# Feed-forward Vector engine chain: incremental bound on the hidden maximum, and fewer waits among the small per-token scalars

A Trainium2 kernel in raw Bass, reviewed for correctness before it was run.

## The reference

~~~python
import numpy as np
import jax
import jax.numpy as jnp
def _softmax(x, axis=-1):
    return jax.nn.softmax(x, axis=axis)
def _gelu(x):
    return jax.nn.gelu(x, approximate=True)
def _silu(x):
    return jax.nn.silu(x)
def _sigmoid(x):
    return jax.nn.sigmoid(x)
def _layernorm(x, axis=-1, eps=1e-05):
    m = jnp.mean(x, axis=axis, keepdims=True)
    v = jnp.var(x, axis=axis, keepdims=True)
    return (x - m) / jnp.sqrt(v + eps)
def _scatter_add(tgt, idx, src, axis=0):
    return tgt.at[idx].add(src)
def _segment_sum(src, seg, n):
    return jax.ops.segment_sum(src, seg, n)
kernel_name = 'mk_xattn_ffn_d1_seqx_r2_350d89'
def setup_inputs(seed: int=0):
    np.random.seed(seed)
    _w = jnp.asarray
    def _rec_inputs():
        import jax
        import jax.numpy as jnp
        _rk = jax.random.key(seed)
        x = 7.22e-05 + 1 * jax.random.normal(jax.random.fold_in(_rk, 1), (16, 224, 512), jnp.float32)
        _lenS = 224 - jax.random.randint(jax.random.fold_in(_rk, 7), (16,), 0, max(1, 224 // 4) + 1, jnp.int32)
        _lenS2 = 750 - jax.random.randint(jax.random.fold_in(_rk, 8), (16,), 0, max(1, 750 // 4) + 1, jnp.int32)
        _ctx_768P = jax.random.normal(jax.random.fold_in(_rk, 11), (16, 16, 384), jnp.float32)
        _ctx_768c = jax.random.dirichlet(jax.random.fold_in(_rk, 511), 0.3 * jnp.ones((16,), jnp.float32), (16, 750))
        _ctx_768t = jnp.einsum('bsk,bkd->bsd', _ctx_768c, _ctx_768P)
        _ctx_768t = _ctx_768t * jax.lax.rsqrt(jnp.mean(jnp.square(_ctx_768t)) + 1e-12) * 0.953939
        ctx_768 = -0.000191848 + 0.999787 * (_ctx_768t + 0.3 * jax.random.normal(jax.random.fold_in(_rk, 611), (16, 750, 384), jnp.float32))
        return (x, ctx_768)
    x, ctx_768 = _rec_inputs()
    def _L0_xattn_setup():
        import jax, jax.numpy as jnp
        import numpy as np
        DIM_Q = 512
        DIM_KV = 384
        N_HEADS = 4
        def _split_heads(x):
            b, l, d = x.shape
            return x.reshape(b, l, N_HEADS, d // N_HEADS).transpose(0, 2, 1, 3)
        key = jax.random.key(seed)
        ks = jax.random.split(key, 7)
        b, lq, lkv = (4, 1024, 1024)
        q = jax.random.normal(ks[0], (b, lq, DIM_Q), dtype=jnp.float32)
        kv = jax.random.normal(ks[1], (b, lkv, DIM_KV), dtype=jnp.float32)
        s_q = 1.0 / np.sqrt(DIM_Q)
        s_kv = 1.0 / np.sqrt(DIM_KV)
        Wq = jax.random.normal(ks[2], (DIM_Q, DIM_Q), dtype=jnp.float32) * s_q
        Wk = jax.random.normal(ks[3], (DIM_Q, DIM_KV), dtype=jnp.float32) * s_kv
        Wv = jax.random.normal(ks[4], (DIM_Q, DIM_KV), dtype=jnp.float32) * s_kv
        Wo = jax.random.normal(ks[5], (DIM_Q, DIM_Q), dtype=jnp.float32) * s_q
        bo = jax.random.normal(ks[6], (DIM_Q,), dtype=jnp.float32) * 0.01
        return {'q': q, 'kv': kv, 'Wq': Wq, 'Wk': Wk, 'Wv': Wv, 'Wo': Wo, 'bo': bo}
    _L0_xattn_all = _L0_xattn_setup()
    _L0_xattn_in = {k: v for k, v in _L0_xattn_all.items() if k in ('Wq', 'Wk', 'Wv', 'Wo', 'bo')}
    del _L0_xattn_all
    def _L0_ffn_setup():
        import jax, jax.numpy as jnp
        import numpy as np
        EPS = 1e-05
        def act_quant(x):
            scale = 127.0 / jnp.clip(jnp.max(jnp.abs(x), axis=-1, keepdims=True), EPS, None)
            q = jnp.clip(jnp.round(x * scale), -128.0, 127.0) / scale
            return x + jax.lax.stop_gradient(q - x)
        def weight_quant(w):
            scale = 1.0 / jnp.clip(jnp.mean(jnp.abs(w)), EPS, None)
            q = jnp.clip(jnp.round(w * scale), -1.0, 1.0) / scale
            return w + jax.lax.stop_gradient(q - w)
        def bitlinear(x, w):
            return act_quant(x) @ weight_quant(w).T
        key = jax.random.key(seed)
        k1, k2, k3, k4 = jax.random.split(key, 4)
        H, I = (512, 2048)
        B, S = (4, 2048)
        init = 0.02
        x = jax.random.normal(k1, (B, S, H), dtype=jnp.float32)
        w_gate = jax.random.normal(k2, (I, H), dtype=jnp.float32) * init
        w_up = jax.random.normal(k3, (I, H), dtype=jnp.float32) * init
        w_down = jax.random.normal(k4, (H, I), dtype=jnp.float32) * init
        return {'x': x, 'w_gate': w_gate, 'w_up': w_up, 'w_down': w_down}
    _L0_ffn_all = _L0_ffn_setup()
    _L0_ffn_in = {k: v for k, v in _L0_ffn_all.items() if k in ('w_gate', 'w_up', 'w_down')}
    del _L0_ffn_all
    return {'x': x, 'ctx_768': ctx_768, 'L0_xattn_Wq': _L0_xattn_in['Wq'], 'L0_xattn_Wk': _L0_xattn_in['Wk'], 'L0_xattn_Wv': _L0_xattn_in['Wv'], 'L0_xattn_Wo': _L0_xattn_in['Wo'], 'L0_xattn_bo': _L0_xattn_in['bo'], 'L0_ffn_w_gate': _L0_ffn_in['w_gate'], 'L0_ffn_w_up': _L0_ffn_in['w_up'], 'L0_ffn_w_down': _L0_ffn_in['w_down']}
def reference(x, ctx_768, L0_xattn_Wq, L0_xattn_Wk, L0_xattn_Wv, L0_xattn_Wo, L0_xattn_bo, L0_ffn_w_gate, L0_ffn_w_up, L0_ffn_w_down):
    import jax
    import jax.numpy as jnp
    def _L0_xattn_ref(q, kv, Wq, Wk, Wv, Wo, bo):
        import jax, jax.numpy as jnp
        import numpy as np
        DIM_Q = 512
        DIM_KV = 384
        N_HEADS = 4
        def _split_heads(x):
            b, l, d = x.shape
            return x.reshape(b, l, N_HEADS, d // N_HEADS).transpose(0, 2, 1, 3)
        qp = q @ Wq.T
        kp = kv @ Wk.T
        vp = kv @ Wv.T
        qh, kh, vh = (_split_heads(qp), _split_heads(kp), _split_heads(vp))
        scale = (DIM_Q // N_HEADS) ** (-0.5)
        scores = jnp.einsum('bhqd,bhkd->bhqk', qh, kh) * scale
        attn = jax.nn.softmax(scores, axis=-1)
        ctx = jnp.einsum('bhqk,bhkd->bhqd', attn, vh)
        b, h, lq, hd = ctx.shape
        ctx = ctx.transpose(0, 2, 1, 3).reshape(b, lq, h * hd)
        return ctx @ Wo.T + bo
    def _L0_ffn_ref(x, w_gate, w_up, w_down):
        import jax, jax.numpy as jnp
        import numpy as np
        EPS = 1e-05
        def act_quant(x):
            scale = 127.0 / jnp.clip(jnp.max(jnp.abs(x), axis=-1, keepdims=True), EPS, None)
            q = jnp.clip(jnp.round(x * scale), -128.0, 127.0) / scale
            return x + jax.lax.stop_gradient(q - x)
        def weight_quant(w):
            scale = 1.0 / jnp.clip(jnp.mean(jnp.abs(w)), EPS, None)
            q = jnp.clip(jnp.round(w * scale), -1.0, 1.0) / scale
            return w + jax.lax.stop_gradient(q - w)
        def bitlinear(x, w):
            return act_quant(x) @ weight_quant(w).T
        g = bitlinear(x, w_gate)
        u = bitlinear(x, w_up)
        h = jnp.square(jax.nn.relu(g)) * u
        return bitlinear(h, w_down)
    x = x + _L0_xattn_ref(_layernorm(x, axis=-1), ctx_768, L0_xattn_Wq, L0_xattn_Wk, L0_xattn_Wv, L0_xattn_Wo, L0_xattn_bo)
    x = x + _L0_ffn_ref(_layernorm(x, axis=-1), L0_ffn_w_gate, L0_ffn_w_up, L0_ffn_w_down)
    return x
_drawn_inputs = setup_inputs
def setup_inputs(seed=0):
    import zlib
    import numpy as np
    out = dict(_drawn_inputs(seed))
    spreads = {}
    factors = {'L0_xattn_bo': 6.205}
    for name, (base, spread) in spreads.items():
        noise = np.random.default_rng([zlib.crc32(name.encode()), seed]).standard_normal(out[name].shape)
        drawn = base * np.exp(spread * noise) if base else spread * noise
        out[name] = jnp.asarray(drawn.astype(out[name].dtype))
    for name, factor in factors.items():
        out[name] = (out[name] * factor).astype(out[name].dtype)
    return out
~~~

## The kernel before

This version passed the check below.

Parts that the change does not touch are left out, as marked.

~~~python
import concourse.bass as bass
from concourse import mybir
from contextlib import ExitStack
fp32 = mybir.dt.float32
fp32r = mybir.dt.float32r
fp16 = mybir.dt.float16
bf16 = mybir.dt.bfloat16
int32 = mybir.dt.int32
int8 = mybir.dt.int8
ALU = mybir.AluOpType
ACT = mybir.ActivationFunctionType
AX = mybir.AxisListType
B, LQ, D = 16, 224, 512
LK, DC = 750, 384
H, HD = 4, 128
FF = 2048
TOK = B * LQ
QT, QR = 2, LQ // 2
KT, KR = 6, LK // 6
KD, KC = D // 128, DC // 128
BANK = 512
CA = 376
ATT_SCALE = float(HD) ** -0.5
LN_EPS = 1e-5
Q_EPS = 1e-5
QMAX = 127.0
ROUND = 1536.0
GUESS = 1597463007.0
NEWTON = 3
PIECE = 1024
PIECES = D * FF // 128 // PIECE
AT_ONCE = 4
HALF = 3 * PIECES // AT_ONCE
PIECE_AFTER = [5, 25, 28, 29]
assert 2 * HALF < B - 1 and AT_ONCE == len(PIECE_AFTER)
ORDER = [("S", 0, 0), ("S", 0, 1), ("V", 0), ("S", 1, 0), ("S", 1, 1), ("V", 1), ("V", 2),
# ... lines 37 to 40 left out
NEXT = ("K", "XT", "Q")
FIRST = [u for u in ORDER if u[0] in NEXT]
LAST = [u for u in ORDER if u[0] not in NEXT]
SPLIT = ("V", "T", "PV", "K", "XT", "Q")
UNITS = len(ORDER)
SPLITS = sum(u[0] in SPLIT for u in ORDER)
SLOTS = 4
VCHAIN = 6
PCHAIN = 4 * NEWTON - 1
# ... lines 50 to 68 left out
def attention(nc, x, kvT, wqT, wkT, wvT, woT, wffn, ident_d, x1_d, ternary, wmean):
    with ExitStack() as ctx:
        def sb(name, shape, dt=fp32):
            return ctx.enter_context(nc.sbuf_tensor("a_" + name, shape, dt))
        def sem(name):
            return ctx.enter_context(nc.semaphore("a_" + name))
# ... lines 75 to 114 left out
        psum = [ctx.enter_context(nc.psum_tensor(f"a_unit{i}", [128, 2 * BANK], fp32)) for i in range(SLOTS)]
# ... lines 116 to 141 left out
        x1_stored = sem("x1_stored")
        vchain = sem("vchain")
        pchain = sem("pchain")
        block = ctx.enter_context(nc.Block())
        WIDE = slice(BANK - CA, BANK - CA + LK)
        TR = slice(BANK - 3 * QR, BANK + 3 * QR)
# ... lines 148 to 206 left out
        def _(pool):
# ... lines 208 to 210 left out
            def newton(b):
                pool.wait_ge(guess_done, b + 1)
                for i in range(NEWTON):
                    steps = [lambda: nc.gpsimd.tensor_tensor(newt[:], rstd[:], rstd[:], ALU.mult),
                             lambda: nc.gpsimd.tensor_tensor(newt[:], newt[:], minus_half_var[:], ALU.mult),
                             lambda: nc.gpsimd.tensor_tensor(newt[:], newt[:], one_half[:], ALU.add),
                             lambda: nc.gpsimd.tensor_tensor(rstd[:], rstd[:], newt[:], ALU.mult)]
                    for k, step in enumerate(steps):
                        if 4 * i + k < PCHAIN:
# ... lines 220 to 223 left out
            def normalise(b, h, q):
                pool.wait_ge(rinv_done, head_tile(b, h, q))
                i = h * QT + q
                nc.gpsimd.tensor_tensor(probs[:, h % 2, q, :], probs[:, h % 2, q, :],
                                        rinv[:, i:i + 1].to_broadcast([QR, LK]), ALU.mult).then_inc(probs_done, 1)
            load_hi(0)
            nc.gpsimd.memset(one_half[:], 1.5).then_inc(one_half_set, 1)
# ... lines 231 to 292 left out
        def _(dve):
# ... lines 294 to 298 left out
            def layernorm_stats(b):
                done = [VCHAIN * b]
                def link(*instructions):
                    for ins in instructions:
                        ins.then_inc(vchain, 1)
                        done[0] = done[0] + 1
                    dve.wait_ge(vchain, done[0])
                dve.wait_ge(xln_in, 16 * b + 16)
                for q in range(QT):
                    nc.vector.bn_stats(stats[:, q, :], xln[:, q, :]).then_inc(vchain, 1)
                done[0] = done[0] + QT
                dve.wait_ge(vchain, done[0])
                nc.vector.memset(half[:], 0.0)
                link(*[nc.vector.bn_aggr(meanvar[:, q, :], stats[:, q, :]) for q in range(QT)])
                link(nc.vector.tensor_scalar(vare[:], meanvar[:, :, 1], LN_EPS, None, ALU.add))
                link(nc.vector.tensor_scalar(half[:].bitcast(int32), vare[:].bitcast(int32), 1, None,
                                             ALU.arith_shift_right))
                nc.vector.tensor_scalar(minus_half_var[:], vare[:], -0.5, None, ALU.mult)
                nc.vector.tensor_scalar(rstd[:].bitcast(int32), half[:].bitcast(int32), -1.0, GUESS,
                                        ALU.mult, ALU.add).then_inc(guess_done, 1)
            def split_kv(b):
                dve.wait_ge(kv_hi_in, 16 * b + 16)
# ... lines 321 to 323 left out
            def use_piece(b, k, pieces):
# ... lines 325 to 327 left out
                if pieces == "sum":
                    ins = nc.vector.tensor_reduce(sums[:, bass.ds(n, 1)], w, AX.X, ALU.add,
                                                  apply_absolute_value=True)
                else:
                    t = ternary[:, bass.ds(n, 1), :].rearrange("p a n -> p (a n)")
                    nc.vector.tensor_scalar(t, w, below_at[:, bass.ds(n, 1)], None, ALU.is_lt).then_inc(below_done, 1)
                    dve.wait_ge(below_done, n + 1)
                    ins = nc.vector.scalar_tensor_tensor(t, w, above_at[:, bass.ds(n, 1)], t,
                                                         ALU.is_gt, ALU.subtract)
                ins.then_inc(piece_used, 1)
            def weight_means():
                dve.wait_ge(allsums_done, 1)
                nc.vector.tensor_reduce(wmean[:], allsums[:, :].rearrange("p (m t) -> p m t", m=3), AX.X, ALU.add)\
                    .then_inc(wchain, 1)
                dve.wait_ge(wchain, 1)
                nc.vector.tensor_scalar(wmean[:], wmean[:], 1.0 / (D * FF), Q_EPS, ALU.mult, ALU.max)\
                    .then_inc(wchain, 1)
                dve.wait_ge(wchain, 2)
                for m in range(3):
                    at = slice(m * PIECES, (m + 1) * PIECES)
                    mean = wmean[:, m:m + 1].to_broadcast([128, PIECES])
                    nc.vector.tensor_scalar(above_at[:, at], mean, 0.5, None, ALU.mult).then_inc(wchain, 1)
                    nc.vector.tensor_scalar(below_at[:, at], mean, -0.5, None, ALU.mult).then_inc(wchain, 1)
                dve.wait_ge(wchain, 8)
            def layernorm_apply(b):
                dve.wait_ge(rstd_done, b + 1)
                for q in range(QT):
                    nc.vector.tensor_scalar(xln[:, q, :], xln[:, q, :], meanvar[:, q, 0:1], rstd[:, q:q + 1],
                                            ALU.subtract, ALU.mult).then_inc(xn_done, 1)
            def invert_sum(b, h, q):
                i = h * QT + q
                dve.wait_ge(exp_done, head_tile(b, h, q))
                nc.vector.reciprocal(rinv[:, i:i + 1], rowsum[:, i:i + 1]).then_inc(rinv_done, 1)
            def batch(units, b, last=False, pieces=None):
                for j, u in units:
# ... lines 363 to 367 left out
                    if u[0] == "S":
                        _, h, q = u
                        i = h * QT + q
                        dve.wait_ge(units_filled, units.filled(j))
                        nc.vector.tensor_reduce(negmax[:, i:i + 1], psum[slot][0:QR, WIDE], AX.X, ALU.max,
                                                negate=True).then_inc(max_done, 1)
                    elif u[0] == "O":
                        q = u[1]
                        dve.wait_ge(units_filled, units.filled(j))
# ... lines 377 to 380 left out
                    else:
                        src, hi, lo, factor = copied(slot, *u)
                        dve.wait_ge(hi_done, units.split(u))
                        if factor == 1.0:
                            ins = nc.vector.tensor_tensor(lo, src, hi.bitcast(fp32), ALU.subtract)
                        else:
                            ins = nc.vector.scalar_tensor_tensor(lo, src, factor, hi.bitcast(fp32),
                                                                 ALU.mult, ALU.subtract)
                        ins.then_inc(lo_done, 1)
                    if j >= 2 and units.order[j - 2][0] == "S":
                        invert_sum(b, *units.order[j - 2][1:])
# ... lines 392 to 408 left out
        def _(pe):
# ... lines 410 to 422 left out
                        for k in range(KC):
                            last = product(u[:, BANK - CA + lo_col:BANK - CA + lo_col + n],
                                           both(w_hi["K"], w_lo["K"], every, k, head),
                                           both(kv_hi, kv_lo, every, k, slice(lo_col, lo_col + n)),
                                           k == 0, k == KC - 1)
                if kind == "V":
                    for t in range(2):
                        rows = slice((2 * a[0] + t) * KR, (2 * a[0] + t + 1) * KR)
                        for k in range(KC):
                            last = product(u[0:KR, t * BANK:(t + 1) * BANK],
                                           both(kv_hi, kv_lo, every, k, rows),
                                           both(w_hi["V"], w_lo["V"], every, k, every), k == 0, k == KC - 1)
                if kind == "XT":
                    for k in range(KD):
                        last = nc.tensor.transpose(u[:, k * QR:(k + 1) * QR],
                                                   xln[:, a[0], k * 128:(k + 1) * 128], ident[0:QR, 0:QR])
                if kind == "Q":
                    for h in range(H):
                        at = (h // 2) * BANK + (h % 2) * LQ
                        for k in range(KD):
                            last = product(u[:, at:at + LQ].rearrange("p (t n) -> p t n", t=QT),
                                           both(w_hi["Q"], w_lo["Q"], every, k, slice(h * HD, (h + 1) * HD)),
                                           both(xt_hi, xt_lo, every, every, k, every), k == 0, k == KD - 1)
                if kind == "S":
                    h, q = a
                    for lo_col, n in ((0, CA), (CA, LK - CA)):
                        last = product(u[0:QR, BANK - CA + lo_col:BANK - CA + lo_col + n],
                                       both(q_hi, q_lo, every, h, slice(q * QR, (q + 1) * QR)),
                                       both(k_hi, k_lo, every, h, slice(lo_col, lo_col + n)), True, True)
                if kind == "T":
                    h, q = a
                    for t in range(KT):
                        at = TR.start + t * QR
                        last = nc.tensor.transpose(u[0:KR, at:at + QR], probs[:, h % 2, q, t * KR:(t + 1) * KR],
                                                   ident[0:QR, 0:QR])
                if kind == "PV":
                    for t in range(KT):
                        last = product(u[:, 0:LQ].rearrange("p (t n) -> p t n", t=QT),
                                       both(v_hi, v_lo, every, t, slice(a[0] * HD, (a[0] + 1) * HD)),
                                       both(pt_hi, pt_lo, every, every, t, every), t == 0, t == KT - 1)
                if kind == "O":
                    for h in range(H):
                        last = product(u[0:QR, 0:D], both(c_hi, c_lo, every, h, slice(a[0] * QR, (a[0] + 1) * QR)),
                                       both(w_hi["O"], w_lo["O"], every, h, every), h == 0, h == H - 1)
                last.then_inc(units_filled, 1)
            def wait_operands(units, b, j, kind, *a):
                following = 0 if b is None else b + 1
                if kind == "K" and a[0] == 0:
                    pe.wait_ge(kv_lo_done, following + 1)
                if kind == "XT":
                    pe.wait_ge(xn_done, QT * following + a[0] + 1)
                if kind == "Q" and b is None:
                    pe.wait_ge(w_lo_done, 2)
                if kind == "O" and a[0] == 0:
                    pe.wait_ge(w_lo_done, 4)
                if kind == "Q":
                    pe.wait_ge(lo_done, units.split(("XT", QT - 1)))
                if kind == "S" and j == 0:
                    pe.wait_ge(lo_done, units.split_before)
                if kind == "T":
                    pe.wait_ge(probs_done, head_tile(b, *a))
                if kind == "PV":
                    pe.wait_ge(lo_done, units.split(("T", a[0], QT - 1)))
                if kind == "O" and a[0] == 0:
                    pe.wait_ge(lo_done, units.split(("PV", H - 1)))
            def wait_slot(units, b, j):
                if j >= SLOTS:
                    u = units.order[j - SLOTS]
                    if u[0] == "S":
                        pe.wait_ge(exp_done, head_tile(b, *u[1:]))
                    elif u[0] == "O":
                        pe.wait_ge(x1_done, QT * b + u[1] + 1 + QT)
                    else:
                        pe.wait_ge(lo_done, units.split(u))
                elif b is not None and j >= SLOTS - QT:
                    pe.wait_ge(x1_done, QT * b + j - (SLOTS - QT) + 1)
            def batch(units, b):
                for j, u in units:
                    wait_operands(units, b, j, *u)
                    wait_slot(units, b, j)
                    fill(units.slot(j), *u)
            pe.wait_ge(w_lo_done, 1)
            pe.wait_ge(const_in, 16)
            batch(Units(FIRST), None)
            pe.wait_ge(w_lo_done, 3)
            over_batches(pe, lambda b, last, _: batch(Units(LAST if last else ORDER, b), b))
TILES = TOK // 128
CHUNKS = FF // BANK
FT = FF // 128
STATS_LINKS = 4
LINKS = 16
def feed_forward(nc, x1_d, bo, ternary, wmean, ident16_d, out):
    with ExitStack() as ctx:
        def sb(name, shape, dt=fp32):
            return ctx.enter_context(nc.sbuf_tensor("f_" + name, shape, dt))
        def sem(name):
            return ctx.enter_context(nc.semaphore("f_" + name))
        def ps(name, shape, dt=fp32):
            return ctx.enter_context(nc.psum_tensor("f_" + name, shape, dt))
        w = [sb(n, [128, PIECES, PIECE], bf16) for n in ("gate", "up", "down_w")]
        gate, up, down_w = (z[:, :, :] for z in w)
        wg, wu = (z.rearrange("p (t c) n -> p t (c n)", t=KD) for z in (gate, up))
        wd = down_w.rearrange("p t (c n) -> p (t c) n", n=D)
        bias = sb("bias", [128, D])
        gate2up = sb("gate2up", [128, 1])
        down_q = sb("down_q", [128, 1])
        ident = sb("ident", [128, 128], fp16)
        xl = sb("xl", [128, D])
        xr = sb("xr", [128, D])
        stats = sb("stats", [128, 6])
        mv = sb("mv", [128, 2])
        vare, half, rstd, newt = (sb(n, [128, 1]) for n in ("vare", "half", "rstd", "newt"))
        minus_half_var = sb("minus_half_var", [128, 1])
        one_half = sb("one_half", [128, 1])
        xmax, xclip, xrec, xscale, xstep, xcube = (sb(n, [128, 1]) for n in
                                                  ("xmax", "xclip", "xrec", "xscale", "xstep", "xcube"))
        hfac = sb("hfac", [128, 1])
        hmax3 = sb("hmax3", [128, CHUNKS - 1])
        hmax, hclip, hrec, hscale = (sb(n, [128, 1]) for n in ("hmax", "hclip", "hrec", "hscale"))
        ystep = sb("ystep", [128, 1])
        xq = sb("xq", [128, D], fp16)
        xqT = sb("xqT", [128, KD, 128], bf16)
        r = sb("r", [128, CHUNKS, BANK])
        h = sb("h", [128, FF])
        hq = sb("hq", [128, FF], fp16)
        hqT = sb("hqT", [128, FT, 128], bf16)
        gu = [ps(f"gu{i}", [128, 2, BANK]) for i in range(2)]
        hT = [ps(f"hT{i}", [128, FT // 2, 128], fp16) for i in range(2)]
        down = ps("down", [128, D])
        xT = ps("xT", [128, KD, 128], fp16)
        const_in = sem("const_in")
        wchain = sem("wchain")
        w_ready = [sem(f"w_ready{m}") for m in range(3)]
        xl_in = sem("xl_in")
        xl_biased = sem("xl_biased")
        xr_biased = sem("xr_biased")
        xr_in = sem("xr_in")
        one_half_set = sem("one_half_set")
        guess_done = sem("guess_done")
        rstd_done = sem("rstd_done")
        pchain = sem("pchain")
        vchain = sem("vchain")
        xq_done = sem("xq_done")
        xT_filled = sem("xT_filled")
        xqT_done = sem("xqT_done")
        gate_filled = sem("gate_filled")
        up_filled = sem("up_filled")
        relu_done = sem("relu_done")
        square_done = sem("square_done")
        h_done = sem("h_done")
        hscale_done = sem("hscale_done")
        hq_done = sem("hq_done")
        hT_filled = sem("hT_filled")
        hqT_done = sem("hqT_done")
        down_filled = sem("down_filled")
        y_done = sem("y_done")
        y_stored = sem("y_stored")
        block = ctx.enter_context(nc.Block())
        def over_tiles(engine, step):
            step(0, True, 2)
            with engine.Fori(1, TILES - 2) as i:
                step(i, False, 2)
            step(TILES - 2, False, 1)
            step(TILES - 1, False, 0)
        @block.sync
        def _(sp):
            def load_xl(i):
                sp.dma_start(xl[:], x1_d[bass.ds(i * 128, 128), :]).then_inc(xl_in, 16)
            def load_xr(i):
                sp.wait_ge(y_stored, 16 * i + 16)
                sp.dma_start(xr[:], x1_d[bass.ds(i * 128, 128), :]).then_inc(xr_in, 16)
            def store(i):
                sp.wait_ge(y_done, i + 2)
                sp.dma_start(out[bass.ds(i * 128, 128), :], xr[:]).then_inc(y_stored, 16)
            sp.sem_inc(y_stored, 16)
            load_xl(0)
            sp.dma_start(bias[:], bo.to_broadcast([128, D])).then_inc(const_in, 16)
            sp.dma_start(ident[:], ident16_d).then_inc(const_in, 16)
            sp.wait_ge(xq_done, 1)
            load_xl(1)
            def step(i, first, left):
                if not first:
                    load_xr(i - 1)
                if left == 2:
                    sp.wait_ge(xq_done, i + 2)
                    load_xl(i + 2)
                if not first:
                    store(i - 1)
            over_tiles(sp, step)
            load_xr(TILES - 1)
            store(TILES - 1)
            sp.wait_ge(y_stored, 16 * TILES + 16)
        @block.gpsimd
        def _(pool):
            nc.gpsimd.memset(one_half[:], 1.5).then_inc(one_half_set, 1)
            pool.wait_ge(one_half_set, 1)
            def newton(i):
                pool.wait_ge(guess_done, i + 1)
                for n in range(NEWTON):
                    steps = [lambda: nc.gpsimd.tensor_tensor(newt[:], rstd[:], rstd[:], ALU.mult),
                             lambda: nc.gpsimd.tensor_tensor(newt[:], newt[:], minus_half_var[:], ALU.mult),
                             lambda: nc.gpsimd.tensor_tensor(newt[:], newt[:], one_half[:], ALU.add),
                             lambda: nc.gpsimd.tensor_tensor(rstd[:], rstd[:], newt[:], ALU.mult)]
                    for k, s in enumerate(steps):
                        if 4 * n + k < PCHAIN:
                            s().then_inc(pchain, 1)
                            pool.wait_ge(pchain, PCHAIN * i + 4 * n + k + 1)
                        else:
                            s().then_inc(rstd_done, 1)
            def add_bias(x1, arrived, signal, i):
                pool.wait_ge(arrived, 16 * i + 16)
                nc.gpsimd.tensor_tensor(x1[:], x1[:], bias[:], ALU.add).then_inc(signal, 1)
            pool.wait_ge(const_in, 32)
            add_bias(xl, xl_in, xl_biased, 0)
            newton(0)
            add_bias(xl, xl_in, xl_biased, 1)
            def step(i, first, left):
                if left:
                    newton(i + 1)
                if not first:
                    add_bias(xr, xr_in, xr_biased, i - 1)
                if left == 2:
                    add_bias(xl, xl_in, xl_biased, i + 2)
            over_tiles(pool, step)
            add_bias(xr, xr_in, xr_biased, TILES - 1)
        @block.scalar
        def _(act):
            def copy_xT(i):
                act.wait_ge(xT_filled, i + 1)
                nc.scalar.activation(xqT[:], xT[:], ACT.Copy, bias=-ROUND).then_inc(xqT_done, 1)
            def copy_hT(i):
                for n in range(2):
                    act.wait_ge(hT_filled, 2 * i + n + 1)
                    nc.scalar.activation(hqT[:, n * FT // 2:(n + 1) * FT // 2, :], hT[n][:], ACT.Copy, bias=-ROUND)\
                        .then_inc(hqT_done, 1)
            def convert(m):
                nc.scalar.activation(w[m][:], ternary[:, m * PIECES:(m + 1) * PIECES, :], ACT.Copy)\
                    .then_inc(w_ready[m], 1)
            def quantise_h(i, n):
                if n == 0:
                    act.wait_ge(hscale_done, i + 1)
                half_h = slice(n * FF // 2, (n + 1) * FF // 2)
                nc.scalar.activation(hq[:, half_h], h[:, half_h], ACT.Copy, bias=ROUND, scale=hscale[:])\
                    .then_inc(hq_done, 1)
            convert(1)
            copy_xT(0)
            def step(i, first, left):
                for c in range(CHUNKS):
                    if c == CHUNKS - 1 and not first:
                        copy_hT(i - 1)
                    act.wait_ge(gate_filled, CHUNKS * i + c + 1)
                    if not first:
                        act.wait_ge(h_done, CHUNKS * (i - 1) + c + 1)
                    nc.scalar.activation(r[:, c, :], gu[c % 2][:, 0, :], ACT.Relu).then_inc(relu_done, 1)
                    if c < 2 and not first:
                        quantise_h(i - 1, c)
                    act.wait_ge(relu_done, CHUNKS * i + c + 1)
                    nc.scalar.activation(r[:, c, :], r[:, c, :], ACT.Square).then_inc(square_done, 1)
                if left:
                    copy_xT(i + 1)
            over_tiles(act, step)
            for n in range(2):
                quantise_h(TILES - 1, n)
            copy_hT(TILES - 1)
        @block.vector
        def _(dve):
            done = [0]
            def link(ins, sem_=wchain):
                ins.then_inc(sem_, 1)
                done[0] = done[0] + 1
                dve.wait_ge(sem_, done[0])
            def layernorm_stats(i):
                dve.wait_ge(xl_biased, i + 1)
                nc.vector.bn_stats(stats[:], xl[:]).then_inc(vchain, 1)
                done[0] = done[0] + 1
                dve.wait_ge(vchain, done[0])
                nc.vector.memset(half[:], 0.0)
                link(nc.vector.bn_aggr(mv[:], stats[:]), vchain)
                link(nc.vector.tensor_scalar(vare[:], mv[:, 1:2], LN_EPS, None, ALU.add), vchain)
                link(nc.vector.tensor_scalar(half[:].bitcast(int32), vare[:].bitcast(int32), 1, None,
                                             ALU.arith_shift_right), vchain)
                nc.vector.tensor_scalar(minus_half_var[:], vare[:], -0.5, None, ALU.mult)
                nc.vector.tensor_scalar(rstd[:].bitcast(int32), half[:].bitcast(int32), -1.0, GUESS,
                                        ALU.mult, ALU.add).then_inc(guess_done, 1)
            def quantise_x(i, odd):
                dve.wait_ge(rstd_done, i + 1)
                link(nc.vector.tensor_scalar(xl[:], xl[:], mv[:, 0:1], rstd[:], ALU.subtract, ALU.mult), vchain)
                link(nc.vector.tensor_reduce(xmax[:], xl[:], AX.X, ALU.max, apply_absolute_value=True), vchain)
                link(nc.vector.tensor_scalar(xclip[:], xmax[:], Q_EPS, None, ALU.max), vchain)
                link(nc.vector.reciprocal(xrec[:], xclip[:]), vchain)
                link(nc.vector.tensor_scalar(xscale[:], xrec[:], QMAX, None, ALU.mult), vchain)
                nc.vector.tensor_scalar(xq[:], xl[:], xscale[:], ROUND, ALU.mult, ALU.add).then_inc(xq_done, 1)
                link(nc.vector.tensor_scalar(xstep[:], xclip[:], 1.0 / QMAX, None, ALU.mult), vchain)
                link(nc.vector.tensor_scalar(xcube[:], xstep[:], xstep[:], xstep[:], ALU.mult, ALU.mult), vchain)
            link(nc.vector.tensor_scalar(gate2up[:], wmean[:, 0:1], wmean[:, 0:1], wmean[:, 1:2], ALU.mult, ALU.mult))
            link(nc.vector.tensor_scalar(down_q[:], wmean[:, 2:3], 1.0 / QMAX, None, ALU.mult))
            done[0] = 0
            nc.vector.tensor_copy(w[0][:], ternary[:, 0:PIECES, :]).then_inc(w_ready[0], 1)
            layernorm_stats(0)
            quantise_x(0, 0)
            nc.vector.tensor_copy(w[2][:], ternary[:, 2 * PIECES:, :]).then_inc(w_ready[2], 1)
            layernorm_stats(1)
            ahead = done[0]
            dve.sem_inc(y_done, 1)
            def output_step(i):
                dve.wait_ge(y_done, i + 1)
                link(nc.vector.tensor_scalar(ystep[:], hclip[:], down_q[:], None, ALU.mult), vchain)
            def residual(i):
                dve.wait_ge(down_filled, i + 1)
                dve.wait_ge(xr_biased, i + 1)
                nc.vector.scalar_tensor_tensor(xr[:], down[:], ystep[:], xr[:], ALU.mult, ALU.add)\
                    .then_inc(y_done, 1)
            def step(i, first, left):
                done[0] = ahead + (0 if first else (i - 1) * LINKS + FIRST_LINKS[0])
                if left == 0:
                    done[0] -= STATS_LINKS
                start = done[0]
                for c in range(CHUNKS):
                    if c == 1:
                        if not first:
                            output_step(i - 1)
                        nc.vector.tensor_scalar(hfac[:], xcube[:], gate2up[:], None, ALU.mult)
                    if c == 2 and left:
                        quantise_x(i + 1, None)
                    dve.wait_ge(square_done, CHUNKS * i + c + 1)
                    dve.wait_ge(up_filled, CHUNKS * i + c + 1)
                    nc.vector.tensor_tensor(h[:, c * BANK:(c + 1) * BANK], gu[c % 2][:, 1, :], r[:, c, :],
                                            ALU.mult).then_inc(h_done, 1)
                    if c >= 1:
                        dve.wait_ge(h_done, CHUNKS * i + c + 1)
                        part = h[:, (c if c > 1 else 0) * BANK:(c + 1) * BANK]
                        ins = nc.vector.tensor_reduce(hmax3[:, c - 1:c], part, AX.X, ALU.max,
                                                      apply_absolute_value=True)
                link(ins, vchain)
                link(nc.vector.tensor_reduce(hmax[:], hmax3[:], AX.X, ALU.max), vchain)
                link(nc.vector.tensor_scalar(hclip[:], hmax[:], hfac[:], Q_EPS, ALU.mult, ALU.max), vchain)
                link(nc.vector.reciprocal(hrec[:], hclip[:]), vchain)
                nc.vector.tensor_scalar(hscale[:], hrec[:], hfac[:], QMAX, ALU.mult, ALU.mult)\
                    .then_inc(hscale_done, 1)
                if left == 2:
                    layernorm_stats(i + 2)
                if not first:
                    residual(i - 1)
                return done[0] - start
            FIRST_LINKS = [0]
            FIRST_LINKS[0] = step(0, True, 2)
            assert FIRST_LINKS[0] + 1 == LINKS, FIRST_LINKS
            with dve.Fori(1, TILES - 2) as i:
                step(i, False, 2)
            step(TILES - 2, False, 1)
            step(TILES - 1, False, 0)
            output_step(TILES - 1)
            residual(TILES - 1)
        @block.tensor
        def _(pe):
            def transpose_x(i):
                pe.wait_ge(xq_done, i + 1)
                for k in range(KD):
                    last = nc.tensor.transpose(xT[:, k, :], xq[:, k * 128:(k + 1) * 128], ident[:])
                last.then_inc(xT_filled, 1)
            def transpose_h(i):
                for n in range(2):
                    pe.wait_ge(hq_done, 2 * i + n + 1)
                    for t in range(FT // 2):
                        at = (n * FT // 2 + t) * 128
                        last = nc.tensor.transpose(hT[n][:, t, :], hq[:, at:at + 128], ident[:])
                    last.then_inc(hT_filled, 1)
            def down_half(i, n):
                pe.wait_ge(hqT_done, 2 * i + n + 1)
                if n == 0:
                    pe.wait_ge(y_done, i + 1)
                for t in range(n * FT // 2, (n + 1) * FT // 2):
                    last = nc.tensor.matmul(down[:], hqT[:, t, :], wd[:, t, :], start=t == 0, stop=t == FT - 1)
                if n == 1:
                    last.then_inc(down_filled, 1)
            pe.wait_ge(const_in, 32)
            transpose_x(0)
            for m in range(3):
                pe.wait_ge(w_ready[m], 1)
            def step(i, first, left):
                pe.wait_ge(xqT_done, i + 1)
                for c in range(CHUNKS):
                    if c == CHUNKS - 1 and not first:
                        transpose_h(i - 1)
                    for n, (side, used, filled) in enumerate(((wg, relu_done, gate_filled),
                                                              (wu, h_done, up_filled))):
                        if not first or c >= 2:
                            pe.wait_ge(used, CHUNKS * i + c - 1)
                        for k in range(KD):
                            ins = nc.tensor.matmul(gu[c % 2][:, n, :], xqT[:, k, :],
                                                   side[:, k, c * BANK:(c + 1) * BANK],
                                                   start=k == 0, stop=k == KD - 1)
                        ins.then_inc(filled, 1)
                if not first:
                    down_half(i - 1, 0)
                if left:
                    transpose_x(i + 1)
                if not first:
                    down_half(i - 1, 1)
            over_tiles(pe, step)
            transpose_h(TILES - 1)
            down_half(TILES - 1, 0)
            down_half(TILES - 1, 1)
def kernel(x, ctx_768, L0_xattn_Wq, L0_xattn_Wk, L0_xattn_Wv, L0_xattn_Wo, L0_xattn_bo,
           L0_ffn_w_gate, L0_ffn_w_up, L0_ffn_w_down):
    import numpy as np
    import concourse.bacc as bacc
    from concourse.bass_utils import run_bass_kernel_spmd
    def pieces(a):
        a = np.asarray(a).T
        a = a.reshape(a.shape[0] // 128, 128, a.shape[1]).transpose(1, 0, 2)
        return a.reshape(128, PIECES, PIECE).transpose(1, 0, 2)
    def turned(a):
        return np.ascontiguousarray(np.asarray(a).T)
    nc = bacc.Bacc("TRN2", target_bir_lowering=False, num_devices=1)
    arrays = {
        "in_x": np.ascontiguousarray(np.asarray(x)).reshape(TOK, D),
        "in_kvT": np.ascontiguousarray(np.transpose(np.asarray(ctx_768), (0, 2, 1))),
        "in_wqT": turned(L0_xattn_Wq), "in_wkT": turned(L0_xattn_Wk),
        "in_wvT": turned(L0_xattn_Wv), "in_woT": turned(L0_xattn_Wo),
        "in_bo": np.ascontiguousarray(np.asarray(L0_xattn_bo)).reshape(1, D),
        "in_wffn": np.concatenate([pieces(w) for w in (L0_ffn_w_gate, L0_ffn_w_up, L0_ffn_w_down)]),
        "in_ident": np.eye(128, dtype=np.float32), "in_ident16": np.eye(128, dtype=np.float16),
    }
    t = {n: nc.dram_tensor(n, a.shape, mybir.dt.from_np(a.dtype), kind="ExternalInput").ap()
         for n, a in arrays.items()}
    x1 = nc.dram_tensor("x1", (TOK, D), fp32, kind="Internal").ap()
    out = nc.dram_tensor("out_y", (TOK, D), fp32, kind="ExternalOutput").ap()
    with ExitStack() as ctx:
        ternary = ctx.enter_context(nc.sbuf_tensor("ternary", [128, 3 * PIECES, PIECE], int8))
        wmean = ctx.enter_context(nc.sbuf_tensor("wmean", [128, 3], fp32))
# ... lines 854 to 859 left out
~~~

## The change

The change shortens the serial Vector chain between the last hidden chunk and `hscale`. The maximum of the earlier chunks is scaled by `hfac` and folded into a running `hbound` before the last chunk's maximum is taken, so after that reduction only one multiply-max is left before the reciprocal. A new helper `mark` counts an instruction on `vchain` without waiting at once. `xstep`, `xcube`, `hfac` and `ystep` use it, so they fill gaps between dependent instructions and later waits cover them.

~~~diff
--- before.py
+++ after.py
@@ -509,9 +509,9 @@
 TILES = TOK // 128
 CHUNKS = FF // BANK
 FT = FF // 128
 STATS_LINKS = 4
-LINKS = 16
+LINKS = 20
 def feed_forward(nc, x1_d, bo, ternary, wmean, ident16_d, out):
     with ExitStack() as ctx:
         def sb(name, shape, dt=fp32):
             return ctx.enter_context(nc.sbuf_tensor("f_" + name, shape, dt))
@@ -537,9 +537,10 @@
         xmax, xclip, xrec, xscale, xstep, xcube = (sb(n, [128, 1]) for n in
                                                   ("xmax", "xclip", "xrec", "xscale", "xstep", "xcube"))
         hfac = sb("hfac", [128, 1])
         hmax3 = sb("hmax3", [128, CHUNKS - 1])
-        hmax, hclip, hrec, hscale = (sb(n, [128, 1]) for n in ("hmax", "hclip", "hrec", "hscale"))
+        hbound = sb("hbound", [128, 2])
+        hclip, hrec, hscale = (sb(n, [128, 1]) for n in ("hclip", "hrec", "hscale"))
         ystep = sb("ystep", [128, 1])
         xq = sb("xq", [128, D], fp16)
         xqT = sb("xqT", [128, KD, 128], bf16)
         r = sb("r", [128, CHUNKS, BANK])
@@ -690,8 +691,11 @@
             def link(ins, sem_=wchain):
                 ins.then_inc(sem_, 1)
                 done[0] = done[0] + 1
                 dve.wait_ge(sem_, done[0])
+            def mark(ins):
+                ins.then_inc(vchain, 1)
+                done[0] = done[0] + 1
             def layernorm_stats(i):
                 dve.wait_ge(xl_biased, i + 1)
                 nc.vector.bn_stats(stats[:], xl[:]).then_inc(vchain, 1)
                 done[0] = done[0] + 1
@@ -708,13 +712,13 @@
                 dve.wait_ge(rstd_done, i + 1)
                 link(nc.vector.tensor_scalar(xl[:], xl[:], mv[:, 0:1], rstd[:], ALU.subtract, ALU.mult), vchain)
                 link(nc.vector.tensor_reduce(xmax[:], xl[:], AX.X, ALU.max, apply_absolute_value=True), vchain)
                 link(nc.vector.tensor_scalar(xclip[:], xmax[:], Q_EPS, None, ALU.max), vchain)
+                mark(nc.vector.tensor_scalar(xstep[:], xclip[:], 1.0 / QMAX, None, ALU.mult))
                 link(nc.vector.reciprocal(xrec[:], xclip[:]), vchain)
+                mark(nc.vector.tensor_scalar(xcube[:], xstep[:], xstep[:], xstep[:], ALU.mult, ALU.mult))
                 link(nc.vector.tensor_scalar(xscale[:], xrec[:], QMAX, None, ALU.mult), vchain)
                 nc.vector.tensor_scalar(xq[:], xl[:], xscale[:], ROUND, ALU.mult, ALU.add).then_inc(xq_done, 1)
-                link(nc.vector.tensor_scalar(xstep[:], xclip[:], 1.0 / QMAX, None, ALU.mult), vchain)
-                link(nc.vector.tensor_scalar(xcube[:], xstep[:], xstep[:], xstep[:], ALU.mult, ALU.mult), vchain)
             link(nc.vector.tensor_scalar(gate2up[:], wmean[:, 0:1], wmean[:, 0:1], wmean[:, 1:2], ALU.mult, ALU.mult))
             link(nc.vector.tensor_scalar(down_q[:], wmean[:, 2:3], 1.0 / QMAX, None, ALU.mult))
             done[0] = 0
             nc.vector.tensor_copy(w[0][:], ternary[:, 0:PIECES, :]).then_inc(w_ready[0], 1)
@@ -725,9 +729,9 @@
             ahead = done[0]
             dve.sem_inc(y_done, 1)
             def output_step(i):
                 dve.wait_ge(y_done, i + 1)
-                link(nc.vector.tensor_scalar(ystep[:], hclip[:], down_q[:], None, ALU.mult), vchain)
+                mark(nc.vector.tensor_scalar(ystep[:], hclip[:], down_q[:], None, ALU.mult))
             def residual(i):
                 dve.wait_ge(down_filled, i + 1)
                 dve.wait_ge(xr_biased, i + 1)
                 nc.vector.scalar_tensor_tensor(xr[:], down[:], ystep[:], xr[:], ALU.mult, ALU.add)\
@@ -740,23 +744,32 @@
                 for c in range(CHUNKS):
                     if c == 1:
                         if not first:
                             output_step(i - 1)
-                        nc.vector.tensor_scalar(hfac[:], xcube[:], gate2up[:], None, ALU.mult)
+                        mark(nc.vector.tensor_scalar(hfac[:], xcube[:], gate2up[:], None, ALU.mult))
                     if c == 2 and left:
                         quantise_x(i + 1, None)
                     dve.wait_ge(square_done, CHUNKS * i + c + 1)
                     dve.wait_ge(up_filled, CHUNKS * i + c + 1)
                     nc.vector.tensor_tensor(h[:, c * BANK:(c + 1) * BANK], gu[c % 2][:, 1, :], r[:, c, :],
                                             ALU.mult).then_inc(h_done, 1)
+                    if c == 3:
+                        dve.wait_ge(vchain, done[0])
+                        mark(nc.vector.tensor_scalar(hbound[:, 1:2], hmax3[:, 1:2], hfac[:], hbound[:, 0:1],
+                                                     ALU.mult, ALU.max))
                     if c >= 1:
                         dve.wait_ge(h_done, CHUNKS * i + c + 1)
                         part = h[:, (c if c > 1 else 0) * BANK:(c + 1) * BANK]
                         ins = nc.vector.tensor_reduce(hmax3[:, c - 1:c], part, AX.X, ALU.max,
                                                       apply_absolute_value=True)
-                link(ins, vchain)
-                link(nc.vector.tensor_reduce(hmax[:], hmax3[:], AX.X, ALU.max), vchain)
-                link(nc.vector.tensor_scalar(hclip[:], hmax[:], hfac[:], Q_EPS, ALU.mult, ALU.max), vchain)
+                    if c == 1:
+                        link(ins, vchain)
+                        mark(nc.vector.tensor_scalar(hbound[:, 0:1], hmax3[:, 0:1], hfac[:], Q_EPS, ALU.mult, ALU.max))
+                    elif c == 2:
+                        mark(ins)
+                    elif c == 3:
+                        link(ins, vchain)
+                link(nc.vector.tensor_scalar(hclip[:], hmax3[:, 2:3], hfac[:], hbound[:, 1:2], ALU.mult, ALU.max), vchain)
                 link(nc.vector.reciprocal(hrec[:], hclip[:]), vchain)
                 nc.vector.tensor_scalar(hscale[:], hrec[:], hfac[:], QMAX, ALU.mult, ALU.mult)\
                     .then_inc(hscale_done, 1)
                 if left == 2:
~~~

## The check

The check is the build for the chip, then a run in the instruction-level simulator with its race detector on. The run must end, and the outputs must be finite and agree with the reference within bounds. The ways it can end:

A. it passes
B. a data race: two accesses to the same memory (SBUF, PSUM or DRAM) that nothing orders, a PSUM bank conflict among them
C. a semaphore race: a wait that different increments can meet, or an increment or clear that is not ordered with a wait and can change what the wait sees
D. deadlock or hang: instructions wait on each other for ever, whether the build finds the cycle, the simulator stops, or the run times out
E. NaN or inf turns up in an output or on the way
F. wrong values: finite, but they differ from the reference by more than the check allows
G. a read of memory that was never written or still holds another tile's data, or an access out of bounds
H. the build refuses the kernel: no space, an operand or instruction that the hardware rules do not allow, or a check of the builder such as low-precision accumulation
I. the chip stops the program with an error

## The review, before the run

**Counts on `vchain`.**
- The preamble gives 4 (stats) + 7 (`quantise_x`) + 4 = 15, so `ahead` is 15 as before. `quantise_x` still has seven increments: five links and two marks.
- A full trip has `ystep` 1, `hfac` 1, `quantise_x` 7, chunk 1 two, chunk 2 one, chunk 3 two, `hclip` and `hrec` two, stats 4. That is 20.
- The first trip has no `ystep`, so it gives 19, and `assert FIRST_LINKS[0] + 1 == LINKS` holds.
- Step 26 (`left == 1`) adds 16. Step 27 starts at `ahead + 26*20 + 19 - 4`, which equals 15 + 19 + 25*20 + 16. The count is exact.
- Every wait on `vchain` uses the full running total, and only the Vector engine increments it. No wait can be met by the wrong increment and none can hang.

**`xstep`, `xcube`.** `xstep` reads `xclip` after its link. `link(... xrec ...)` waits for a total that includes `xstep`, so `xcube` reads finished data. `link(... xscale ...)` then covers `xcube`, which `hfac` reads one step later. Safe.

**`hfac`.** It is taken from `xcube` at chunk 1, before `quantise_x(i + 1)` replaces `xcube` at chunk 2. `link(ins, vchain)` in chunk 1 covers it before its first use. Its overwrite follows the previous `hscale`, through the stats links or, in the last step, the `y_done` wait. Safe.

**`hbound`, `hmax3`.**
- Column 0 of `hbound` is written after the chunk 1 link.
- `dve.wait_ge(vchain, done[0])` at chunk 3 covers that write and the marked chunk 2 reduction, also when `left == 0` and `quantise_x` is absent.
- The chunk 3 link covers `hbound[:, 1:2]` and `hmax3[:, 2:3]` before `hclip` reads them.
- Overwrites in the next trip come after these waits. All columns are written before they are read.

**`h`, PSUM, other engines.** Waits on `square_done`, `up_filled` and `h_done` are unchanged. `xq` still signals `xq_done` itself.

**Numerics and build.** `hfac` is positive, so taking the maximum after scaling gives the same bound. Two fp32 pointer scalars in one `tensor_scalar` were already in use. `hmax` has no remaining reader.

**`ystep`, the place of least trust.** `output_step` now ends in `mark(nc.vector.tensor_scalar(ystep[:], hclip[:], down_q[:], ...))` and no longer waits. Inside a step this is covered: `output_step(i - 1)` runs at chunk 1, and the chunk 1 and chunk 3 links and the `hclip` and `hrec` links all come before `residual(i - 1)`.

The tail is different:

`output_step(TILES - 1)`
`residual(TILES - 1)`

No link stands between these two calls. `residual` waits only for `down_filled >= 28` and `xr_biased >= 28`, then reads `ystep[:]` as a pointer scalar. Neither wait implies that the `ystep` write has completed:
- The last `down_filled` comes from PE work gated by `hqT_done` and `y_done >= 28`. Those go back to `hscale` and `residual(26)`, both issued before the `ystep` write.
- The last `xr_biased` goes back through `load_xr(27)` and `y_stored` to `store(26)` and `y_done >= 28`, again before that write.

Nobody waits for the final `vchain` increment, and the old `link` supplied exactly this wait. The Trainium skill's VectorE page says a same-engine read after write is not made safe by program order, and names a `[P,1]` scalar operand being read stale.

The kernel's own habits point the same way. It waits on `relu_done` between two ScalarE instructions, on `h_done` before a Vector reduction, and on `y_done` before overwriting `ystep`. A detector that follows semaphores should report the unordered write and read of `ystep`. The value itself would probably be right in simulation, so wrong numbers are unlikely to come first.

The pass case needs the detector to accept same-engine program order or to look only at overlap in time.

Chances: A 11%, B 84%, C 2%, D 1%, E 0%, F 1%, G 0%, H 1%, I 0%.
Forecast: B

## The result

The version failed with a data race.

~~~text
RaceCondition: Single-core race (core 0)
READ(f_ystep) without proper synchronization with prior op WRITE(f_ystep) which is DVE instruction #1759, but this READ is only synchronized with DVE instructions through #1758.
Prior Instruction I-4655 : DVE TensorScalarPtr wait:S[f_y_done]>=28 out=[dt.float32@f_ystep_set:[[1, 128], [1, 1]]] in=[dt.float32@f_hclip_set:[[1, 128], [1, 1]], dt.float32@f_down_q_set:[[1, 128], [1, 1]]] op0=AluOpType.mult reverse0=False op1=AluOpType.bypass reverse1=False apply_transpose=False is_tensor_scalar_addr=False is_scalar_tensor_tensor=False is_tensor_tensor_scan=False negate_second_output=False  update:S[f_vchain]++1
Current Instruction I-4658 : DVE TensorScalarPtr wait:S[f_xr_biased]>=28 out=[dt.float32@f_xr_set:[[512, 128], [1, 512]]] in=[dt.float32@f_down_set:[[512, 128], [1, 512]], dt.float32@f_ystep_set:[[1, 128], [1, 1]], dt.float32@f_xr_set:[[512, 128], [1, 512]]] op0=AluOpType.mult reverse0=False op1=AluOpType.add reverse1=False apply_transpose=False is_tensor_scalar_addr=False is_scalar_tensor_tensor=True is_tensor_tensor_scan=False negate_second_output=False  update:S[f_y_done]++1
~~~

## The repair

A later version passed the same check. Against the failing version:

~~~diff
--- before.py
+++ after.py
@@ -766,31 +766,32 @@
                         mark(nc.vector.tensor_scalar(hbound[:, 0:1], hmax3[:, 0:1], hfac[:], Q_EPS, ALU.mult, ALU.max))
                     elif c == 2:
                         mark(ins)
                     elif c == 3:
                         link(ins, vchain)
                 link(nc.vector.tensor_scalar(hclip[:], hmax3[:, 2:3], hfac[:], hbound[:, 1:2], ALU.mult, ALU.max), vchain)
                 link(nc.vector.reciprocal(hrec[:], hclip[:]), vchain)
                 nc.vector.tensor_scalar(hscale[:], hrec[:], hfac[:], QMAX, ALU.mult, ALU.mult)\
                     .then_inc(hscale_done, 1)
+                if not first:
+                    residual(i - 1)
                 if left == 2:
                     layernorm_stats(i + 2)
-                if not first:
-                    residual(i - 1)
                 return done[0] - start
             FIRST_LINKS = [0]
             FIRST_LINKS[0] = step(0, True, 2)
             assert FIRST_LINKS[0] + 1 == LINKS, FIRST_LINKS
             with dve.Fori(1, TILES - 2) as i:
                 step(i, False, 2)
             step(TILES - 2, False, 1)
             step(TILES - 1, False, 0)
             output_step(TILES - 1)
+            dve.wait_ge(vchain, done[0])
             residual(TILES - 1)
         @block.tensor
         def _(pe):
             def transpose_x(i):
                 pe.wait_ge(xq_done, i + 1)
                 for k in range(KD):
                     last = nc.tensor.transpose(xT[:, k, :], xq[:, k * 128:(k + 1) * 128], ident[:])
                 last.then_inc(xT_filled, 1)
             def transpose_h(i):
~~~

## Which parts matter

Each of these was run through the same check:

- only the part of the repair at lines 775 to 778 (from `if left == 2:`) of the failing version: failed with a data race, as before
- only the part of the repair at lines 788 to 788 (from `residual(TILES - 1)`) of the failing version: passed the check

## Why

**The cause.** The change altered `output_step` so that it ends in a count without a wait:

`mark(nc.vector.tensor_scalar(ystep[:], hclip[:], down_q[:], None, ALU.mult))`

The old `link` incremented `vchain` and then waited for the new total. `mark` only increments. `residual` then reads `ystep[:]` as its scalar operand, and some wait must stand between the two.

**Inside a step the wait exists.** `output_step(i - 1)` runs at chunk 1 and `residual(i - 1)` runs at the end of the step. Between them stand the chunk 1 and chunk 3 links and the links of `hclip` and `hrec`. Each waits for a `vchain` total that already includes the `ystep` increment.

**In the tail it does not.** The last tile is finished by two adjacent calls:

`output_step(TILES - 1)`
`residual(TILES - 1)`

`TILES` is 16 * 224 / 128 = 28. The tool's write waits for `S[f_y_done]>=28`, which is `output_step(27)`, since `output_step(i)` waits for `i + 1`. The read waits for `S[f_xr_biased]>=28`, which is `residual(27)`. Both are therefore the tail pair.

**What orders the read.** `y_done` starts at 1 and `residual(i)` raises it to `i + 2`, so 28 proves that `residual(26)` is complete.
- `down_filled >= 28` needs `down_half(27, 0)`, which waits for `y_done >= 28`. It also needs the `hscale_done` signal of tile 27, which was issued before `residual(26)`.
- `xr_biased >= 28` needs `load_xr(27)`, which waits for `y_stored >= 448`. That value is reached by `store(26)`, which waits for `y_done >= 28`.

Neither chain reaches past `residual(26)`. The next Vector instruction in code order is the `ystep` write. This fits the message: the write is "DVE instruction #1759", and the read is synchronized only "through #1758". That #1758 is `residual(26)` follows from code order, provided the numbers count consecutive Vector instructions; no instruction list is printed.

The `ystep` write does increment `S[f_vchain]`, but nothing waits for that last increment.

**The repair.** The part that matters is the added line

`dve.wait_ge(vchain, done[0])`

before `residual(TILES - 1)`. Run alone, it passed the check. It waits for exactly the increment of the `ystep` write.

The numbers agree:
- the preamble gives 15, the first step 19, the 25 loop trips 20 each and step 26 gives 16, together 550;
- step 27 adds 9, and the tail write adds 1, so `done[0]` is 560;
- `vchain` has received exactly 560 increments.

The wait can be met, and only after the write completes. It is a true ordering, so it cures the fault and does not merely quiet the checker.

**The unrelated part.** Moving `residual(i - 1)` ahead of `layernorm_stats(i + 2)` changes only the order inside a step. Run alone, it failed with a data race, as before. Inside a step the `hclip` and `hrec` links already precede `residual` in either position.

Restoring `link` in `output_step` should also order the pair, at the price of a wait in every step but the first (not run).

The evidence does not show whether the simulated `ystep` value was right or stale, because the detector stopped the run first.

## On a chip

Probably no harm in practice, though nothing was run on a chip. The Trainium skill's VectorE page reports stale `[P,1]` scalar reads between consecutive Vector instructions with no semaphore, but by the code this read also waits for sixteen matmuls, a store, a load and a bias add that all start only after `y_done` reaches 28. The `ystep` write can start at that same moment and covers one element per partition, so it is protected by timing and not by a guarantee.

## The review in hindsight

The review was right in letter and place. The deciding step was to separate the two call sites of `output_step`: it listed the links that cover the pair inside a step, then wrote "No link stands between these two calls" for the tail. It did not stop at the two waits in `residual`. It followed `down_filled` and `xr_biased` back to their sources and found that both end at `y_done >= 28`, before the `ystep` write. The tool's message, with its write at `S[f_y_done]>=28` and its read at `S[f_xr_biased]>=28`, shows the same pair.

The count of `vchain` as exact also stands: the one-line repair waits on that running total and passes. The remark that the value would probably be right in simulation was marked as a guess and remains untested.

## What to carry to other kernels

When a wait is removed because later waits will cover it, check every call site of the helper, and above all the tail after the loop, where the covering instructions may no longer stand between producer and consumer. A count that adds up exactly shows that no wait asks for a miscounted total; it does not show that anything waits for the last increment. For each remaining wait, follow its semaphore back to its source and see whether that source is ordered after the completion of the write in question. A Vector instruction that reads what an earlier Vector instruction wrote still needs such a wait or an explicit drain for this race detector.
